# A change to a kernel

A Trainium2 kernel in raw Bass. Each change is traced through the code before it is run; then its result is given, and at the end why.

## The inputs

The reference program's inputs, by name, type and shape:

~~~text
x: float32 [64, 32, 512]
itok_B_0_7: int32 [64]
itok_B_2182_4065: int32 [64]
itok_Bx16_0_63: int32 [64, 16]
itok_B_207_1644: int32 [64]
_lenS: int32 [64]
L0_cond_W_sess: float32 [8, 32, 64]
L0_cond_b_sess: float32 [8, 64]
L0_cond_W2: float32 [64, 32]
L0_cond_b2: float32 [32]
L0_ffn_W: float32 [512, 512]
L0_ffn_b: float32 [512]
L0_ffn_Wq: float32 [256, 512]
L0_ffn_Wk: float32 [256, 512]
L0_ffn_A: float32 [8, 16, 512]
L0_ffn_Bm: float32 [8, 512, 16]
L1_cond_Wq: float32 [4096, 512]
L1_cond_Wk: float32 [1024, 512]
L1_cond_Wv: float32 [1024, 512]
L1_cond_Wo: float32 [512, 4096]
L1_cond_q_norm_w: float32 [128]
L1_cond_k_norm_w: float32 [128]
L1_cond_k_cache: float32 [64, 32, 8, 128]
L1_cond_v_cache: float32 [64, 32, 8, 128]
L1_ffn_weight: float32 [512, 512]
L1_ffn_bias: float32 [512]
L1_ffn_gate_w: float32 [8, 512]
L1_ffn_in_channel_scale: float32 [8, 512]
L1_ffn_out_channel_scale: float32 [8, 512]
~~~

## The kernel

This version passes the check below. Parts that the changes do not touch are left out, as marked.

~~~python
import math
from contextlib import ExitStack
import numpy as np
import concourse.bass as bass
from concourse import mybir
F32 = mybir.dt.float32
F32R = mybir.dt.float32r
I32 = mybir.dt.int32
ALU = mybir.AluOpType
ACT = mybir.ActivationFunctionType
AX = mybir.AxisListType
P = 128
B, S, D = 64, 32, 512
BT = P // S
NT = B // BT
DC = D // P
HID = 64
NE, DK, RANK = 8, 32, 16
HQ, HK, HD = 32, 8, 128
REP = HQ // HK
PAGES, PSIZE, NPP = 64, 32, 16
L = NPP * PSIZE
G4 = 4
# ... lines 24 to 29 stand in the diff
PI2_C = 2 * math.pi - PI2_A - PI2_B
ROUND = 12582912.0
def started(turn):
    return not (isinstance(turn, int) and turn == 0)
def split3(pe, out, lhs, rhs, start, stop):
    pe.matmul(out, lhs[0], rhs[0], start=start, stop=False)
    pe.matmul(out, lhs[0], rhs[1], start=False, stop=False)
    return pe.matmul(out, lhs[1], rhs[0], start=False, stop=stop)
def tables(nc, t, d):
    with ExitStack() as ctx:
        def sb(name, shape, dt=F32):
            return ctx.enter_context(nc.sbuf_tensor(name, shape, dt))
        def sem(name):
            return ctx.enter_context(nc.semaphore(name))
        ids_i = sb("ids_i", [P, B], I32)
        counts_i = sb("counts_i", [P, B], I32)
        table_i = sb("table_i", [P, B * NPP], I32)
        frames_i = sb("frames_i", [P, B], I32)
        cached_i = sb("cached_i", [P, B], I32)
        chan_i = sb("chan_i", [P, 1], I32)
        time_i = sb("time_i", [P, DC], I32)
        key_i = sb("key_i", [P, L], I32)
        slots = sb("slots", [P, BT])
        chan_f = sb("chan_f", [P, 1])
        ids_f = sb("ids_f", [P, B])
# ... lines 55 to 68 left out
        block = ctx.enter_context(nc.Block())
        n_loads = [0]
        @block.sync
        def _(sp):
            def everywhere(dst, src):
                return sp.dma_start(dst[:], src.rearrange("(o n) -> o n", o=1).to_broadcast([dst.shape[0], src.shape[0]]))
            everywhere(ids_i, d["ids"]).then_inc(ids_in, 16)
            for dst, src in ((counts_i, d["counts"]), (table_i, d["table"]), (frames_i, d["frames"]),
                             (cached_i, d["cached"])):
                n_loads[0] += 1
                everywhere(dst, src).then_inc(loaded, 16)
# ... lines 80 to 83 left out
            for dst, src in ((t["b2"], d["b2"]), (t["freq"], d["freq"]), (t["qw"], d["qw"]), (t["kw"], d["kw"]),
                             (t["bias0"], d["b0"])):
                everywhere(dst, src).then_inc(t["small_in"], 16)
        @block.vector
        def _(dve):
# ... lines 89 to 93 left out
            def of_tile(dst, src):
                for j in range(BT):
                    rows = slice(j * S, (j + 1) * S)
                    ins = nc.vector.tensor_copy(dst[rows, :], src[rows, :].rearrange("p (t j) -> p t j", j=BT)[:, :, j])
# ... lines 98 to 113 left out
            then(nc.vector.tensor_tensor(t["seen4"][:], slots[:].unsqueeze(1).to_broadcast([P, NT, BT]),
                                         seen[:].unsqueeze(2).to_broadcast([P, NT, BT]), ALU.mult))
# ... lines 116 to 123 left out
            for j in range(G4):
                rows = slice(j * S, (j + 1) * S)
# ... lines 126 to 130 left out
        def _(pool):
# ... lines 132 to 160 left out
def sessions(nc, t, d):
    with ExitStack() as ctx:
        def sb(name, shape, dt=F32):
            return ctx.enter_context(nc.sbuf_tensor(name, shape, dt))
        def ps(name, shape):
            return ctx.enter_context(nc.psum_tensor(name, shape, F32))
        def sem(name):
            return ctx.enter_context(nc.semaphore(name))
        xt = [sb(f"s_xt{i}", [P, D]) for i in range(2)]
        wcur = [sb(f"wcur{i}", [P, BT, HID]) for i in range(2)]
        hid = [[sb(f"hid{i}_{k}", [P, D]) for k in range(2)] for i in range(2)]
        bsel = sb("bsel", [P, NT * 2])
        ypre = sb("ypre", [P, DC, BT, S])
        psH = [[ps(f"psH{i}_{k}", [P, D]) for k in range(2)] for i in range(2)]
# ... lines 175 to 186 left out
        block = ctx.enter_context(nc.Block())
        @block.sync
        def _(sp):
# ... lines 190 to 195 left out
            sp.dma_start(t["w0"][:], d["w0"]).then_inc(t["weights_in"], 16)
            sp.dma_start(t["wqk"][:, :, 0, :], d["wq0"]).then_inc(t["weights_in"], 16)
            sp.dma_start(t["wqk"][:, :, 1, :], d["wk0"]).then_inc(t["weights_in"], 16)
            sp.dma_start(t["wa"][:], d["wa"]).then_inc(t["weights_in"], 16)
            sp.dma_start(t["bm"][:], d["bm"]).then_inc(t["weights_in"], 16)
# ... lines 201 to 204 left out
        def _(pool):
# ... lines 206 to 210 left out
            angle, turn, part = t["angle"], t["turn"], t["part"]
            pool.wait_ge(t["small_in"], 16 * t["smalls"])
            then(nc.gpsimd.tensor_tensor(angle[:], t["pos"][:].unsqueeze(2).to_broadcast([P, NT, HD // 2]),
                                         t["freq"][:].unsqueeze(1).to_broadcast([P, NT, HD // 2]), ALU.mult))
            for quarter, out in ((0.0, t["sin"]), (0.25, t["cos"])):
                then(nc.gpsimd.tensor_scalar(turn[:], angle[:], 1 / (2 * math.pi), quarter, ALU.mult, ALU.add))
                then(nc.gpsimd.tensor_scalar(turn[:], turn[:], ROUND, -ROUND, ALU.add, ALU.add))
                for n, pi2 in enumerate((PI2_A, PI2_B, PI2_C)):
                    then(nc.gpsimd.tensor_scalar(part[:], turn[:], -pi2, None, ALU.mult))
                    then(nc.gpsimd.tensor_tensor(out[:], part[:], (angle if n == 0 else out)[:], ALU.add))
# ... lines 221 to 223 left out
        def _(pe):
            def hidden(tile, u, turn):
# ... lines 226 to 229 left out
                for k in range(2):
                    mm = pe.matmul(psH[u][k][:], wcur[u][:, 2 * k:2 * k + 2, :].rearrange("p j h -> p (j h)"), xt[u][:],
                                   start=True, stop=True)
                mm.then_inc(hid_mm, 1)
            def body(tile, u, turn):
# ... lines 235 to 239 left out
                for c in range(DC):
                    for k in range(2):
                        mm = pe.matmul(psY[u][:, c, 2 * k:2 * k + 2, :], hid[u][k][:, c * P:(c + 1) * P], t["w2"][:],
                                       start=True, stop=True)
                mm.then_inc(y_mm, 1)
# ... lines 245 to 250 left out
        def _(act):
# ... lines 252 to 262 left out
        def _(dve):
            def weights(tile, u):
                if not below(tile, 2):
                    dve.wait_ge(hid_mm, tile - 1)
                dve.wait_ge(t["session_in"], 16 * (tile + 1))
                nc.vector.tensor_tensor(wcur[u][:],
                                        t["wsel"][:, bass.ds(tile, 1), :].to_broadcast([P, BT, HID]),
                                        t["seen4"][:, bass.ds(tile, 1), :].rearrange("p a j -> p (a j)").unsqueeze(2)
                                        .to_broadcast([P, BT, HID]), ALU.mult).then_inc(wcur_ready, 1)
            def body(tile, u, turn):
                if not among_last(tile, 2):
                    weights(tile + 2, u)
                dve.wait_ge(y_mm, tile + 1)
                nc.vector.tensor_tensor(ypre[:], psY[u][:],
                                        t["b2"][:].unsqueeze(1).unsqueeze(1).to_broadcast([P, DC, BT, S]),
                                        ALU.add).then_inc(ypre_ready, 1)
                dve.wait_ge(ypre_ready, tile + 1)
                nc.vector.tensor_tensor(t["yT"][:, :, bass.ds(tile * P, P)].rearrange("p c (b s) -> p c b s", s=S), ypre[:],
                                        t["tmask"][:, :, bass.ds(tile * BT, BT)].unsqueeze(3)
                                        .to_broadcast([P, DC, BT, S]), ALU.mult).then_inc(yT_ready, 1)
                dve.wait_ge(yT_ready, tile + 1)
            dve.wait_ge(bias_mm, 1)
            for i in range(2):
                half = slice(i * HID, (i + 1) * HID)
                nc.vector.tensor_copy(bsel[half, :], psB[half, :].rearrange("p (n i) -> p n i", i=2)[:, :, i])\
                    .then_inc(bias_ready, 1)
            for u in range(2):
                weights(u, u)
            pairs(dve, body)
def layer0(nc, t, d):
    with ExitStack() as ctx:
        def sb(name, shape, dt=F32):
            return ctx.enter_context(nc.sbuf_tensor(name, shape, dt))
        def ps(name, shape):
            return ctx.enter_context(nc.psum_tensor(name, shape, F32))
        def sem(name):
            return ctx.enter_context(nc.semaphore(name))
# ... lines 300 to 339 left out
        block = ctx.enter_context(nc.Block())
        @block.sync
        def _(sp):
# ... lines 343 to 357 left out
        def _(pool):
# ... lines 359 to 365 left out
            for w, ca, sa in ((t["qw"], t["cosq"], t["sinq"]), (t["kw"], t["cosk"], t["sink"])):
                w1 = w[:, 0:half].unsqueeze(1).to_broadcast([P, NT, half])
                w2 = w[:, half:HD].unsqueeze(1).to_broadcast([P, NT, half])
# ... lines 369 to 371 left out
                then(nc.gpsimd.tensor_tensor(t["part"][:], t["sin"][:], w2, ALU.mult))
                then(nc.gpsimd.tensor_scalar(sa[:, :, 0:half], t["part"][:], -1.0, None, ALU.mult))
        @block.tensor
        def _(pe):
            def x1_transposes(tile, u):
# ... lines 377 to 379 left out
                for c in range(DC):
                    mm = pe.transpose(psX[:, c, :], x1[u][:, c * P:(c + 1) * P], t["ident"][:])
                mm.then_inc(xT_mm, 1)
            def body(tile, u, turn):
# ... lines 384 to 387 left out
                for c in range(DC):
                    mm = pe.matmul(psA[:].rearrange("p e r -> p (e r)"), yt[u][:, c, :], t["wa"][:, c, :],
                                   start=(c == 0), stop=(c == DC - 1))
                mm.then_inc(qk_mm, 1)
# ... lines 392 to 401 left out
            pe.wait_ge(t["weights_in"], 16 * 5)
# ... lines 403 to 405 left out
        def _(act):
            def tile_sources(tile, u):
                if not below(tile, 2):
                    act.wait_ge(sum_mm, tile - 1)
                nc.scalar.activation(yt[u][:], t["yT"][:, :, bass.ds(tile * P, P)], ACT.Copy).then_inc(yt_ready, 1)
            def high(tile):
                act.wait_ge(xT_mm, tile + 1)
                nc.scalar.activation(t["xThi"][:, :, bass.ds(tile * P, P)], psX[:], ACT.Copy).then_inc(hi_ready, 1)
            def body(tile, u, turn):
                act.wait_ge(qk_mm, tile + 1)
                nc.scalar.activation(kk[:], psQK[:, 1, :], ACT.Copy, scale=1.0 / math.sqrt(DK)).then_inc(kk_ready, 1)
# ... lines 417 to 421 left out
                nc.scalar.activation(whT[:], psT[:], ACT.Copy).then_inc(whT_ready, 1)
# ... lines 423 to 430 left out
        def _(dve):
            def low(tile):
                dve.wait_ge(hi_ready, tile + 1)
                nc.vector.tensor_tensor(t["xTlo"][:, :, bass.ds(tile * P, P)], psX[:],
                                        t["xThi"][:, :, bass.ds(tile * P, P)].bitcast(F32),
                                        ALU.subtract).then_inc(lo_ready, 1)
# ... lines 437 to 442 left out
            def body(tile, u, turn):
# ... lines 444 to 454 left out
                nc.vector.tensor_tensor(wh[:], psA[:], wn[:].unsqueeze(2).to_broadcast([P, NE, RANK]),
# ... lines 456 to 464 left out
def projections(nc, t, d):
    NQ, NKC = HQ * HD // D, HK * HD // D
    NG = NQ + 2 * NKC
    U = 4
    with ExitStack() as ctx:
        def sb(name, shape, dt=F32):
            return ctx.enter_context(nc.sbuf_tensor(name, shape, dt))
        def ps(name, shape):
            return ctx.enter_context(nc.psum_tensor(name, shape, F32))
        def sem(name):
            return ctx.enter_context(nc.semaphore(name))
# ... lines 476 to 503 left out
        block = ctx.enter_context(nc.Block())
# ... lines 505 to 508 left out
        def _(sp):
# ... lines 510 to 543 left out
        def _(pool):
            nc.gpsimd.memset(eps[:], EPS).then_inc(eps_ready, 1)
            def body(turn, u):
# ... lines 547 to 553 left out
                nc.gpsimd.tensor_tensor(turned[u][:], straight[u % 2][:],
                                        rstd[:, u, :].unsqueeze(2).to_broadcast([P, G4, HD]), ALU.mult)\
# ... lines 556 to 562 left out
        def _(pe):
            def transposes(m, i):
# ... lines 565 to 567 left out
                for h in range(G4):
                    mm = pe.transpose(psTr[i % 2][:, h, :, :].rearrange("p j s -> p (j s)"),
                                      turned[i % U][:, h, :], t["ident"][:])
                mm.then_inc(heads_mm, 1)
            def chunk(g, w, heads):
                pe.wait_ge(wlo_ready, g + 1)
                for tile in range(NT):
                    n = g * NT + tile
                    if heads and not is_first(n, U):
                        pe.wait_ge(parts_ready, n - 3)
                    if not heads:
                        pe.wait_ge(stage_ready, n - 3)
                    cols = slice(tile * P, (tile + 1) * P)
                    for c in range(DC):
                        mm = split3(pe, psP[tile % U][:].rearrange("p h n -> p (h n)"),
                                    (t["xThi"][:, c, cols], t["xTlo"][:, c, cols]),
                                    (whi[w][:, c, :], wlo[w][:, c, :]), c == 0, c == DC - 1)
                    mm.then_inc(proj_mm, 1)
                    if heads and not is_first(n, 2):
# ... lines 587 to 597 left out
        def _(act):
            def weights(g, w, turn):
                act.wait_ge(w_in[w], 16 * (turn + 1))
                if started(turn):
                    act.wait_ge(proj_mm, (g - 1) * NT)
                nc.scalar.activation(whi[w][:], wraw[w][:], ACT.Copy).then_inc(whi_ready, 1)
# ... lines 604 to 613 left out
            def copy_out(turn, u):
# ... lines 615 to 618 left out
                nc.scalar.activation(stage[u % 2][:].rearrange("p j h s -> p h j s"), psTr[u % 2][:], ACT.Copy)\
                    .then_inc(stage_ready, 1)
            def chunk(g, w, turn0, peel):
                weights(g + 1, 1 - w, turn0 + w)
# ... lines 623 to 632 left out
            weights(0, 0, 0)
# ... lines 634 to 640 left out
            weights(NG - 1, 1, NG // 2 - 1)
            with act.Fori(NN // U, NG * NT // U) as turn:
                for u in range(U):
# ... lines 644 to 646 left out
                    nc.scalar.activation(stage[u % 2][:].rearrange("p j h s -> p (j h s)"),
                                         psP[u][:].rearrange("p h n -> p (h n)"), ACT.Copy)\
                        .then_inc(stage_ready, 1)
        @block.vector
        def _(dve):
            def weights(g, w):
                dve.wait_ge(whi_ready, g + 1)
                nc.vector.tensor_tensor(wlo[w][:], wraw[w][:], whi[w][:].bitcast(F32), ALU.subtract)\
                    .then_inc(wlo_ready, 1)
            def norms(turn, u, tile, cos, sin):
# ... lines 657 to 662 left out
                c = cos[:, bass.ds(tile, 1), :].to_broadcast([P, G4, HD])
                s = sin[:, bass.ds(tile, 1), :].to_broadcast([P, G4, HD])
# ... lines 665 to 668 left out
            def chunk(g, w, cos, sin, peel=False):
                weights(g + 1, 1 - w)
# ... lines 671 to 676 left out
            weights(0, 0)
# ... lines 678 to 684 left out
            weights(NG - 1, 1)
def attention(nc, t, d):
    ROWS = REP * S
    NH = HK
# ... lines 689 to 697 left out
    HW = W // 2
    with ExitStack() as ctx:
        def sb(name, shape, dt=F32):
            return ctx.enter_context(nc.sbuf_tensor(name, shape, dt))
        def ps(name, shape):
            return ctx.enter_context(nc.psum_tensor(name, shape, F32))
        def sem(name):
            return ctx.enter_context(nc.semaphore(name))
# ... lines 706 to 750 left out
        block = ctx.enter_context(nc.Block())
        def zero(x, n=1):
            return isinstance(x, int) and x < n
# ... lines 754 to 759 left out
        def _(sp):
# ... lines 761 to 772 left out
                    sp.dma_start(kst[i][:, k, :, :].rearrange("p h n -> p (h n)"),
                                 d["kT"][bass.ds(page, 1), :, :].rearrange("a p n -> (a p) n")).then_inc(k_in[i], 16)
                sp.dma_start(kst[i][:, NPP, :, :].rearrange("p h n -> p (h n)"),
                             d["kTn"][bass.ds(b, 1), :, :].rearrange("a p n -> (a p) n")).then_inc(k_in[i], 16)
                if not early:
                    sp.wait_ge(qlo_ready, b - 1)
                sp.dma_start(qst[i][:], d["qT"][bass.ds(b, 1), :, :].rearrange("a p n -> (a p) n")).then_inc(q_in[i], 16)
            def new_values(g, j):
                b = g * BT + j
                if not zero(b):
                    sp.wait_ge(pv_mm, b * NH)
                src = d["vn"].rearrange("(b s) (q h n) -> h b s q n", s=S, q=HK // G4, h=G4)
                for h in range(G4):
                    sp.dma_start(vnew[h * S:(h + 1) * S, :, h, :],
                                 src[h, bass.ds(b, 1), :, :, :].rearrange("a s q n -> (a s) q n")).then_inc(vnew_in, 16)
            batch(0, 0, True)
            batch(0, 1, True)
            sp.wait_ge(zeroed, 1)
            new_values(0, 0)
            batch(0, 2)
            new_values(0, 1)
            batch(0, 3)
            new_values(0, 2)
            with sp.Fori(1, NG) as g:
                for j in range(BT):
# ... lines 798 to 803 stand in the diff
            copied = pool.alloc_register("copied")
            pool.reg_mov(copied, 0)
            def values(g, j, early=False):
                b, i = g * BT + j, j % 2
                if not early:
                    pool.wait_ge(pv_mm, b * NH - NH)
                nc.gpsimd.tensor_copy(rows[i][:], t["vrows"][:, bass.ds(b, 1), :].rearrange("p a c -> p (a c)"))\
                    .then_inc(rows_ready, 1)
                pool.reg_add(copied, copied, 1)
                pool.wait_ge(zeroed, 1)
                pool.wait_ge(rows_ready, copied)
                gather(i, 0)
            def gather(i, c):
                nc.gpsimd.indirect_dma_start(vst[i][:, c, :], None, d["v"],
                                             bass.IndirectOffsetOnAxis(rows[i][:, c:c + 1], 0)).then_inc(v_in[i], 16)
            def low(g, l):
                m, i, h = g * STEPS + l, l // NH % 2, l % NH
                pool.wait_ge(khi_ready, m + 1)
                nc.gpsimd.tensor_tensor(klo[:, h, :].rearrange("p (k n) -> p k n", n=PSIZE), kst[i][:, :, h, :],
                                        khi[:, h, :].rearrange("p (k n) -> p k n", n=PSIZE).bitcast(F32), ALU.subtract)\
                    .then_inc(klo_ready, 1)
            values(0, 0, True)
            for c in range(1, CH):
                gather(0, c)
            for l in range(SPLIT):
# ... lines 829 to 832 left out
            def group(g, last):
                for l in range(STEPS):
                    if l + SPLIT < STEPS or not last:
                        low(g, l + SPLIT)
                    if (l // NH + 1 < BT or not last) and not zero(g * STEPS + l, NH):
# ... lines 838 to 843 left out
        def _(pe):
            def scores(g, l):
                m, i, h = g * STEPS + l, l // NH % 2, l % NH
                if not zero(m, 2):
                    pe.wait_ge(s_ready, m - 1)
                if l % G4 == G4 - 1 and not zero(m, G4):
# ... lines 850 to 853 left out
                qs = slice(h * ROWS, (h + 1) * ROWS)
                for k in range(2):
                    ks = slice(k * HW, (k + 1) * HW)
                    mm = split3(pe, psS[l % 2][:, k, 0:HW], (qhi[i][:, qs], qlo[i][:, qs]),
                                (khi[:, h, ks], klo[:, h, ks]), True, True)
                mm.then_inc(s_mm, 1)
            def transposes(g, l, last=False):
                m = g * STEPS + l
                pe.wait_ge(p_ready, m + 1)
                if not zero(m, 2):
                    pe.wait_ge(pT_ready, m - 1)
                for c in range(CH):
                    mm = pe.transpose(psT[l % 2][:, c * P:(c + 1) * P], p_sb[:, l % NH, c * P:(c + 1) * P], t["ident"][:])
                mm.then_inc(pT_mm, 1)
# ... lines 868 to 872 left out
            def products(g, l):
# ... lines 874 to 879 left out
                if l % G4 == 0 and not zero(quad, 2):
                    pe.wait_ge(oT_ready, quad - 1)
                pe.wait_ge(pT_ready, m + 1)
                for c in range(CH):
                    mm = pe.matmul(out[:, l % G4, :], vst[i][:, c, h * HD:(h + 1) * HD], pT[l % 4][:, c * P:(c + 1) * P],
                                   start=(l % G4 == 0 and c == 0), stop=False, skip_group_check=True)
                if l % G4 == G4 - 1:
# ... lines 887 to 889 left out
                    for k in range(G4):
                        mm = pe.matmul(out[:, k, :], vnew[:, h // G4, k, :], pTn[l // G4 % 2][:],
                                       start=False, stop=(k == G4 - 1), skip_group_check=True)
                mm.then_inc(pv_mm, 1)
# ... lines 894 to 906 left out
        def _(act):
            def queries(g, j):
                b, i = g * BT + j, j % 2
                act.wait_ge(q_in[i], 16 * (g * (BT // 2) + j // 2 + 1))
                if not zero(b, 2):
                    act.wait_ge(s_mm, b * NH - NH)
                nc.scalar.activation(qhi[i][:], qst[i][:], ACT.Copy).then_inc(qhi_ready, 1)
            def high(g, l):
# ... lines 915 to 917 left out
                if not zero(m, NH):
                    act.wait_ge(s_mm, m - NH + 1)
                nc.scalar.activation(khi[:, h, :].rearrange("p (k n) -> p k n", n=PSIZE), kst[i][:, :, h, :], ACT.Copy)\
# ... lines 921 to 926 left out
            def probs_out(g, l):
                m = g * STEPS + l
                act.wait_ge(pT_mm, m + 1)
                if not zero(m, 4):
                    act.wait_ge(pv_mm, m - 3)
                nc.scalar.activation(pT[l % 4][:], psT[l % 2][:], ACT.Copy).then_inc(pT_ready, 1)
                if l % G4 == G4 - 1:
                    quad = g * QUADS + l // G4
                    act.wait_ge(pTn_mm, quad + 1)
                    if not zero(quad, 2):
                        act.wait_ge(pv_mm, (quad - 1) * G4)
                    nc.scalar.activation(pTn[l // G4 % 2][:], psN, ACT.Copy).then_inc(pTn_ready, 1)
# ... lines 939 to 946 left out
            def group(g, last):
                for l in range(STEPS):
# ... lines 949 to 956 left out
                    if l % G4 == 1 and not zero(g * STEPS + l, G4):
# ... lines 958 to 971 left out
        def _(dve):
            def queries(g, j):
                b, i = g * BT + j, j % 2
                dve.wait_ge(qhi_ready, b + 1)
                nc.vector.tensor_tensor(qlo[i][:], qst[i][:], qhi[i][:].bitcast(F32), ALU.subtract).then_inc(qlo_ready, 1)
                if not zero(b, 2):
# ... lines 978 to 980 left out
            def scores_done(g, l):
# ... lines 982 to 984 left out
                if not zero(m, NH):
# ... lines 986 to 1004 left out
            def output(g, q):
                quad = g * QUADS + q
                dve.wait_ge(pv_mm, (quad + 1) * G4)
                if not zero(quad, 2):
# ... lines 1009 to 1011 left out
            nc.vector.memset(mask[1][:, L:W], 0.0).then_inc(mask_ready, 1)
            queries(0, 0)
            for l in range(AHEAD):
                if l > 1:
                    norm(0, l - 2)
                    norm_new(0, l - 2)
                scores_done(0, l)
                least(0, l)
            def group(g, last):
                for l in range(STEPS):
                    ahead = l + AHEAD < STEPS or not last
                    if l + AHEAD - 2 < STEPS or not last:
                        norm(g, l + AHEAD - 2)
                        if ahead:
                            scores_done(g, l + AHEAD)
                        norm_new(g, l + AHEAD - 2)
                    if ahead:
                        least(g, l + AHEAD)
                    if l % G4 == 0 and not zero(g * STEPS + l):
                        output(g, l // G4 - 1)
                    if l % NH == 1 and (l // NH + 1 < BT or not last):
                        queries(g, l // NH + 1)
            groups(dve, group)
            output(NG - 1, QUADS - 1)
def output_ffn(nc, t, d):
# ... lines 1037 to 1043 stand in the diff
        def ps(name, shape):
            return ctx.enter_context(nc.psum_tensor(name, shape, F32))
# ... lines 1046 to 1053 stand in the diff
        gate = sb("gate", [P, DC, NE])
        in_sc = sb("in_sc", [NE, D])
        out_sc = sb("out_sc", [NE, D])
        bias1 = sb("bias1", [P, D])
        att = sb("att", [P, D])
        attT = sb("attT", [P, DC * P])
        zhi = sb("zhi", [P, DC * P], F32R)
        zlo = sb("zlo", [P, DC * P], F32R)
        rneg = sb("rneg", [P, 1])
        rex = sb("rex", [P, NE])
        rsum = sb("rsum", [P, 1])
        rrec = sb("rrec", [P, 1])
        route = sb("route", [P, NE])
        routeT = sb("routeT", [NE, P])
        x1b = sb("x1b", [P, D])
        psW = [ps(f"psW{i}", [P, D]) for i in range(2)]
        psF = ps("psF", [P, D])
# ... lines 1071 to 1076 stand in the diff
        sign_ready = sem("o_sign_ready")
        oT_high = sem("o_oT_high")
        oT_low = sem("o_oT_low")
        wo_mm = sem("o_wo_mm")
        att_ready = sem("o_att_ready")
        attT_mm = sem("o_attT_mm")
        attT_ready = sem("o_attT_ready")
        logit_mm = sem("o_logit_mm")
        rneg_ready = sem("o_rneg_ready")
        rex_ready = sem("o_rex_ready")
        rrec_ready = sem("o_rrec_ready")
        route_ready = sem("o_route_ready")
        routeT_mm = sem("o_routeT_mm")
        routeT_ready = sem("o_routeT_ready")
        in_mm = sem("o_in_mm")
        z_ready = sem("o_z_ready")
        zhi_ready = sem("o_zhi_ready")
        zlo_ready = sem("o_zlo_ready")
        out_mm = sem("o_out_mm")
        osc_ready = sem("o_osc_ready")
        ffn_mm = sem("o_ffn_mm")
        scaled = sem("o_scaled")
        biased = sem("o_biased")
        fin_ready = sem("o_fin_ready")
        x1_in = sem("o_x1_in")
# ... lines 1102 to 1108 stand in the diff
            body(0, 0)
            body(1, 1)
            with eng.Fori(1, NT // 2) as pair:
                for u in range(2):
                    body(pair * 2 + u, u)
        @block.sync
        def _(sp):
            def raw_heads(tile, i):
# ... lines 1117 to 1136 stand in the diff
                sp.dma_start(x1b[:], d["wb"][:, c, :]).then_inc(wb_in, 16)
            sp.wait_ge(sign_ready, 2 * DC)
            def body(tile, u):
                for i in range(2):
                    sp.wait_ge(oT_low, tile * PARTS + 2 * i + 2)
                    raw_heads(tile + 1, i)
                if not zero(tile):
                    sp.wait_ge(fin_ready, tile)
                    sp.dma_start(d["out"][bass.ds((tile - 1) * P, P), :], att[:]).then_inc(fin_out, 16)
                sp.dma_start(x1b[:], d["x1"][bass.ds(tile * P, P), :]).then_inc(x1_in, 16)
            body(0, 0)
            with sp.Fori(1, NT - 1) as tile:
                body(tile, 0)
            sp.wait_ge(fin_ready, NT - 1)
            sp.dma_start(d["out"][(NT - 2) * P:(NT - 1) * P, :], att[:]).then_inc(fin_out, 16)
            sp.dma_start(x1b[:], d["x1"][(NT - 1) * P:NT * P, :]).then_inc(x1_in, 16)
            sp.wait_ge(fin_ready, NT)
            sp.dma_start(d["out"][(NT - 1) * P:NT * P, :], att[:]).then_inc(fin_out, 16)
            sp.wait_ge(fin_out, 16 * NT)
        @block.gpsimd
        def _(pool):
            pool.wait_ge(weights_in, 16 * 4)
            def add(tile):
                pool.wait_ge(scaled, tile + 1)
                nc.gpsimd.tensor_tensor(att[:], att[:], bias1[:], ALU.add).then_inc(biased, 1)
                pool.wait_ge(biased, tile + 1)
                pool.wait_ge(x1_in, 16 * (tile + 1))
                nc.gpsimd.tensor_tensor(att[:], att[:], x1b[:], ALU.add).then_inc(fin_ready, 1)
            add(0)
            with pool.Fori(1, NT) as tile:
                add(tile)
        @block.tensor
        def _(pe):
            def product(tile, u, k):
                if k % 4 == 0:
# ... lines 1172 to 1180 stand in the diff
                if k == 1:
                    pe.wait_ge(att_ready, tile + 1)
                    if not zero(tile):
                        pe.wait_ge(osc_ready, tile)
                    for c in range(DC):
                        mm = pe.transpose(psF[:, c * P:(c + 1) * P], att[:, c * P:(c + 1) * P], t["ident"][:])
                    mm.then_inc(attT_mm, 1)
                if k == 3:
                    pe.wait_ge(attT_ready, tile + 1)
                    for c in range(DC):
                        mm = pe.matmul(psF[:, 0:NE], attT[:, c * P:(c + 1) * P], gate[:, c, :],
                                       start=(c == 0), stop=(c == DC - 1))
                    mm.then_inc(logit_mm, 1)
                if k == 6:
                    pe.wait_ge(route_ready, tile + 1)
                    pe.transpose(psF[0:NE, 0:P], route[:], t["ident"][:]).then_inc(routeT_mm, 1)
                if k == 8:
                    pe.wait_ge(routeT_ready, tile + 1)
                    for c in range(DC):
                        mm = pe.matmul(psF[:, c * P:(c + 1) * P], in_sc[:, c * P:(c + 1) * P], routeT[:],
                                       start=True, stop=True)
                    mm.then_inc(in_mm, 1)
                if k == 11:
                    pe.wait_ge(zlo_ready, tile + 1)
                    pe.matmul(psF[:], routeT[:], out_sc[:], start=True, stop=True).then_inc(out_mm, 1)
                    if not zero(tile):
                        pe.wait_ge(scaled, tile)
                    for c in range(DC):
# ... lines 1209 to 1215 stand in the diff
            pe.wait_ge(sign_ready, 2 * DC)
            def body(tile, u):
                for k in range(16):
                    product(tile, u, k)
                    ffn(tile - 1, k)
            body(1, 1)
            with pe.Fori(1, NT // 2) as pair:
                for u in range(2):
                    body(pair * 2 + u, u)
            for k in range(12):
# ... lines 1226 to 1239 stand in the diff
                for j in range(BT):
                    ins = nc.scalar.activation(oThi[:, q * HP:(q + 1) * HP, j * S:(j + 1) * S], src[:, j, :, :], ACT.Copy)
                ins.then_inc(oT_high, 1)
            def ffn(tile, u, k):
                if k == 0:
                    act.wait_ge(wo_mm, (tile + 1) * PARTS)
                    if not zero(tile):
                        act.wait_ge(fin_out, 16 * tile)
                    nc.scalar.activation(att[:], psW[u][:], ACT.Copy).then_inc(att_ready, 1)
                if k == 1:
                    act.wait_ge(attT_mm, tile + 1)
                    if not zero(tile):
                        act.wait_ge(zlo_ready, tile)
                    nc.scalar.activation(attT[:], psF[:], ACT.Copy).then_inc(attT_ready, 1)
                if k == 2:
                    act.wait_ge(rneg_ready, tile + 1)
                    nc.scalar.activation(rex[:], psF[:, 0:NE], ACT.Exp, bias=rneg[:, 0:1], accum_out=rsum[:, 0:1])\
                        .then_inc(rex_ready, 1)
                if k == 3:
                    act.wait_ge(routeT_mm, tile + 1)
                    nc.scalar.activation(routeT[:], psF[0:NE, 0:P], ACT.Copy).then_inc(routeT_ready, 1)
                if k == 4:
                    act.wait_ge(z_ready, tile + 1)
                    if not zero(tile):
                        act.wait_ge(ffn_mm, tile)
                    nc.scalar.activation(zhi[:], attT[:], ACT.Copy).then_inc(zhi_ready, 1)
                if k == 5:
                    act.wait_ge(out_mm, tile + 1)
                    nc.scalar.activation(att[:], psF[:], ACT.Copy).then_inc(osc_ready, 1)
# ... lines 1269 to 1274 stand in the diff
                for k in range(6):
                    ffn(tile, u, k)
                    for q in range(PARTS):
                        if after[q] == k and not (isinstance(tile, int) and tile >= NT - 2):
                            high(tile + 2, u, q)
            body(0, 0)
            body(1, 1)
            with act.Fori(1, NT // 2 - 1) as pair:
                for u in range(2):
                    body(pair * 2 + u, u)
            body(NT - 2, 0)
# ... lines 1286 to 1297 stand in the diff
                src = raw[i][:].rearrange("p (j h s) -> p j h s", j=BT, s=S)[:, :, (q % 2) * HP:(q % 2 + 1) * HP, :]
                for j in range(BT):
                    at = (slice(None), slice(q * HP, (q + 1) * HP), slice(j * S, (j + 1) * S))
                    ins = nc.vector.tensor_tensor(oTlo[at], src[:, j, :, :], oThi[at].bitcast(F32), ALU.subtract)
# ... lines 1302 to 1307 stand in the diff
                dve.wait_ge(sign_ready, 2 * c + 1)
                nc.vector.scalar_tensor_tensor(out=wb[:, c, :], in0=x1b[:], scalar=0.0, in1=att[:],
                                               op0=ALU.is_gt, op1=ALU.subtract).then_inc(sign_ready, 1)
                dve.wait_ge(sign_ready, 2 * c + 2)
            for q in range(PARTS):
                low(1, q)
            def ffn(tile, k):
                if k == 2:
                    dve.wait_ge(logit_mm, tile + 1)
                    nc.vector.tensor_reduce(rneg[:], psF[:, 0:NE], AX.X, ALU.max, negate=True).then_inc(rneg_ready, 1)
                    dve.wait_ge(rex_ready, tile + 1)
                    nc.vector.reciprocal(rrec[:], rsum[:]).then_inc(rrec_ready, 1)
                    dve.wait_ge(rrec_ready, tile + 1)
                    nc.vector.tensor_scalar(route[:], rex[:], rrec[:, 0:1], None, ALU.mult).then_inc(route_ready, 1)
                if k == 3:
                    dve.wait_ge(in_mm, tile + 1)
                    nc.vector.tensor_tensor(attT[:], psF[:], attT[:], ALU.mult).then_inc(z_ready, 1)
                if k == 4:
                    dve.wait_ge(zhi_ready, tile + 1)
                    nc.vector.tensor_tensor(zlo[:], attT[:], zhi[:].bitcast(F32), ALU.subtract).then_inc(zlo_ready, 1)
                if k == 5:
                    dve.wait_ge(ffn_mm, tile + 1)
                    dve.wait_ge(osc_ready, tile + 1)
                    nc.vector.tensor_tensor(att[:], psZ[:], att[:], ALU.mult).then_inc(scaled, 1)
            after = {0: 2, 1: 3, 2: 4, 3: 5}
            def body(tile, u):
                for k in range(2, 6):
                    ffn(tile, k)
                    for q in range(PARTS):
# ... lines 1337 to 1345 left out
def adaln_ffn_program(nc, d):
    with ExitStack() as ctx:
        def sb(name, shape, dt=F32):
            return ctx.enter_context(nc.sbuf_tensor(name, shape, dt))
# ... lines 1350 to 1355 left out
        with ExitStack() as early:
            def sbe(name, shape, dt=F32):
                return early.enter_context(nc.sbuf_tensor(name, shape, dt))
# ... lines 1359 to 1362 left out
            with ExitStack() as first:
                def sbf(name, shape, dt=F32):
                    return first.enter_context(nc.sbuf_tensor(name, shape, dt))
                t["w2"] = sbf("w2", [P, 2 * S])
                t["b2"] = sbf("b2", [P, S])
                t["bs"] = sbf("bs", [8, 2, HID])
                t["bias0"] = sbf("bias0", [P, D])
                t["freq"] = sbf("freq", [P, HD // 2])
                t["qw"] = sbf("qw", [P, HD])
                t["kw"] = sbf("kw", [P, HD])
                t["onehot"] = sbf("onehot", [8, B])
                t["wrows"] = sbf("wrows", [P, NT], I32)
                t["wsel"] = sbf("wsel", [P, NT, HID])
                t["seen4"] = sbf("seen4", [P, NT, BT])
                t["tmask"] = sbf("tmask", [P, DC, B])
                t["pos"] = sbf("pos", [P, NT])
                for name in ("angle", "turn", "part", "sin", "cos"):
                    t[name] = sbf(name, [P, NT, HD // 2])
                t["yT"] = sbf("yT", [P, DC, B * S])
                t["w0"] = sbf("w0", [P, DC, D])
                t["wqk"] = sbf("wqk", [P, DC, 2, NE * DK])
                t["wa"] = sbf("wa", [P, DC, NE * RANK])
                t["bm"] = sbf("bm", [NE * RANK, D])
                t["small_in"] = first.enter_context(nc.semaphore("small_in"))
                t["smalls"] = 9
                t["session_in"] = first.enter_context(nc.semaphore("session_in"))
                t["weights_in"] = first.enter_context(nc.semaphore("weights_in"))
                tables(nc, t, d)
# ... lines 1391 to 1396 stand in the diff
    import concourse.bacc as bacc
    from concourse.bass_utils import run_bass_kernel_spmd
    def flat(name, shape):
        return np.asarray(inputs[name]).reshape(shape)
    def by_chunk(w):
        w = np.asarray(w)
        return w.T.reshape(-1, P, w.shape[0]).transpose(1, 0, 2)
    wqkv = np.concatenate([np.asarray(inputs[f"L1_cond_{n}"]) for n in ("Wq", "Wk", "Wv")])
    freq = (1.0 / np.float32(THETA) ** (np.arange(0, HD, 2, dtype=np.float32) / np.float32(HD))).astype(np.float32)
    arrays = {
        "x": flat("x", (B * S, D)),
        "ids": flat("itok_B_0_7", (B,)),
        "frames": flat("itok_B_2182_4065", (B,)),
        "table": flat("itok_Bx16_0_63", (B * NPP,)),
        "cached": flat("itok_B_207_1644", (B,)),
        "counts": flat("_lenS", (B,)),
        "freq": freq,
        "w_sess": flat("L0_cond_W_sess", (8 * S, HID)),
        "b_sess": flat("L0_cond_b_sess", (8, HID)),
        "w2": flat("L0_cond_W2", (HID, S)),
        "b2": flat("L0_cond_b2", (S,)),
        "w0": by_chunk(inputs["L0_ffn_W"]),
        "b0": flat("L0_ffn_b", (D,)),
        "wq0": by_chunk(inputs["L0_ffn_Wq"]),
# ... lines 1421 to 1428 left out
        "wo": flat("L1_cond_Wo", (D, HQ, HD)).transpose(2, 1, 0),
        "wb": by_chunk(inputs["L1_ffn_weight"]),
        "b1": flat("L1_ffn_bias", (D,)),
        "gate": by_chunk(inputs["L1_ffn_gate_w"]),
        "in_sc": flat("L1_ffn_in_channel_scale", (NE, D)),
        "out_sc": flat("L1_ffn_out_channel_scale", (NE, D)),
# ... lines 1435 to 1439 left out
    for name, shape in (("x1", (B * S, D)), ("qT", (B, HD, HQ * S)), ("kTn", (B, HD, HK * S)),
                        ("vn", (B * S, HK * HD)), ("oT", (B, HD, HQ * S))):
# ... lines 1442 to 1446 left out
~~~

## The check

Each version is built for the chip and then run in the instruction-level simulator with its race detector on. The run must end, and the outputs must be finite and agree with the reference within bounds. A version can fail by a data race, a semaphore race, a deadlock, NaN or inf, wrong values, a read of memory that it has not written, or a refusal by the build. The simulator fills memory that was never written with NaN and refuses most reads of bytes that still belong to an earlier tile.

## Change 1, to the kernel above

~~~diff
--- before.py
+++ after.py
@@ -24,6 +24,7 @@
 THETA, EPS = 10000.0, 1e-6
 SCALE = 1.0 / math.sqrt(HD)
 MASKED = -1e30
+WO_PIECE = 4
 BIG = 3e38
 PI2_A = 6.28125
 PI2_B = 4058 / 2**21
@@ -798,6 +799,10 @@
                     batch(g, j)
                     new_values(g, j - 1)
             new_values(NG, -1)
+            for k in range(HQ // 2 // WO_PIECE):
+                heads = slice(k * WO_PIECE, (k + 1) * WO_PIECE)
+                sp.dma_start(t["wo_first"][:, heads, :].rearrange("p h n -> p (h n)"),
+                             d["wo"][:, heads, :].rearrange("p h n -> p (h n)")).then_inc(t["wo_first_in"], 16)
         @block.gpsimd
         def _(pool):
             nc.gpsimd.memset(vnew[:], 0.0).then_inc(zeroed, 1)
@@ -1037,7 +1042,7 @@
     PARTS = 4
     HP = HQ // PARTS
     HR = HQ // 2
-    WR = 4
+    WR = WO_PIECE
     with ExitStack() as ctx:
         def sb(name, shape, dt=F32):
             return ctx.enter_context(nc.sbuf_tensor(name, shape, dt))
@@ -1046,8 +1051,10 @@
         def sem(name):
             return ctx.enter_context(nc.semaphore(name))
         wohi = sb("wohi", [P, HQ, D], F32R)
-        wolo = sb("wolo", [P, HQ, D], F32R)
-        raw = [sb(f"raw{i}", [P, WR * D]) for i in range(2)]
+        place = [t["wo_first_at"], nc.sbuf_base]
+        wo = [t["wo_first"], sb("wo_second", [P, HQ // 2, D])]
+        wolo = [nc.alloc_sbuf_tensor_at(f"wolo{i}", [P, HQ // 2, D], F32R, offset=place[i]) for i in range(2)]
+        raw = [sb(f"raw{i}", [P, HR * P]) for i in range(2)]
         oThi = sb("oThi", [P, HQ, P], F32R)
         oTlo = sb("oTlo", [P, HQ, P], F32R)
         wb = sb("wb", [P, DC, D], F32R)
@@ -1071,6 +1078,7 @@
         psZ = ps("psZ", [P, D])
         weights_in = sem("o_weights_in")
         raw_in = [sem(f"o_raw_in{i}") for i in range(2)]
+        wo_in = sem("o_wo_in")
         wo_high = sem("o_wo_high")
         wo_low = sem("o_wo_low")
         wb_in = sem("o_wb_in")
@@ -1102,7 +1110,11 @@
         fin_out = sem("o_fin_out")
         block = ctx.enter_context(nc.Block())
         NW = HQ // WR
-        RAW0 = 16 * NW // 2
+        NH2 = NW // 2
+        def piece(k):
+            i, at = k // NH2, slice(k % NH2 * WR, (k % NH2 + 1) * WR)
+            return [w[:, part, :].rearrange("p h n -> p (h n)")
+                    for w, part in ((wo[i], at), (wohi, slice(k * WR, (k + 1) * WR)), (wolo[i], at))]
         def zero(x, n=1):
             return isinstance(x, int) and x < n
         def tiles(eng, body):
@@ -1117,20 +1129,16 @@
                 src = d["oT"].rearrange("(t j) p (q n) -> t q p j n", j=BT, q=2)
                 sp.dma_start(raw[i][:].rearrange("p (j n) -> p j n", j=BT),
                              src[bass.ds(tile, 1), i, :, :, :].rearrange("a p j n -> (a p) j n")).then_inc(raw_in[i], 16)
-            for k in range(NW):
-                if k >= 2:
-                    sp.wait_ge(wo_low, k - 1)
-                sp.dma_start(raw[k % 2][:].rearrange("p (h n) -> p h n", n=D), d["wo"][:, k * WR:(k + 1) * WR, :])\
-                    .then_inc(raw_in[k % 2], 16)
-                if k == 1:
-                    sp.dma_start(gate[:], d["gate"]).then_inc(weights_in, 16)
-                    sp.dma_start(in_sc[:], d["in_sc"]).then_inc(weights_in, 16)
-                    sp.dma_start(out_sc[:], d["out_sc"]).then_inc(weights_in, 16)
-                    sp.dma_start(bias1[:], d["b1"].rearrange("(o n) -> o n", o=1).to_broadcast([P, D]))\
-                        .then_inc(weights_in, 16)
             for i in range(2):
-                sp.wait_ge(wo_low, NW - 1 + i)
                 raw_heads(0, i)
+            for k in range(NH2, NW):
+                sp.dma_start(piece(k)[0], d["wo"][:, k * WR:(k + 1) * WR, :].rearrange("p h n -> p (h n)"))\
+                    .then_inc(wo_in, 16)
+            sp.dma_start(gate[:], d["gate"]).then_inc(weights_in, 16)
+            sp.dma_start(in_sc[:], d["in_sc"]).then_inc(weights_in, 16)
+            sp.dma_start(out_sc[:], d["out_sc"]).then_inc(weights_in, 16)
+            sp.dma_start(bias1[:], d["b1"].rearrange("(o n) -> o n", o=1).to_broadcast([P, D]))\
+                .then_inc(weights_in, 16)
             for c in range(DC):
                 if c:
                     sp.wait_ge(sign_ready, 2 * c)
@@ -1172,9 +1180,11 @@
                     pe.wait_ge(oT_low, tile * PARTS + k // 4 + 1)
                 if k == 0 and not zero(tile, 2):
                     pe.wait_ge(att_ready, tile - 1)
+                if zero(tile) and k % (WR // 2) == 0:
+                    pe.wait_ge(wo_low, k // (WR // 2) + 1)
                 for h in (2 * k, 2 * k + 1):
-                    mm = split3(pe, psW[u][:], (oThi[:, h, :], oTlo[:, h, :]), (wohi[:, h, :], wolo[:, h, :]),
-                                h == 0, h == HQ - 1)
+                    mm = split3(pe, psW[u][:], (oThi[:, h, :], oTlo[:, h, :]),
+                                (wohi[:, h, :], wolo[h // HR][:, h % HR, :]), h == 0, h == HQ - 1)
                 if k % 4 == 3:
                     mm.then_inc(wo_mm, 1)
             def ffn(tile, k):
@@ -1209,7 +1219,6 @@
                         pe.matmul(psZ[:], zhi[:, c * P:(c + 1) * P], wb[:, c, :], start=(c == 0), stop=False)
                         mm = pe.matmul(psZ[:], zlo[:, c * P:(c + 1) * P], wb[:, c, :], start=False, stop=(c == DC - 1))
                     mm.then_inc(ffn_mm, 1)
-            pe.wait_ge(wo_low, NW)
             for k in range(16):
                 product(0, 0, k)
             pe.wait_ge(weights_in, 16 * 4)
@@ -1226,14 +1235,17 @@
                 ffn(NT - 1, k)
         @block.scalar
         def _(act):
-            for k in range(NW):
-                act.wait_ge(raw_in[k % 2], 16 * (k // 2 + 1))
-                nc.scalar.activation(wohi[:, k * WR:(k + 1) * WR, :].rearrange("p h n -> p (h n)"), raw[k % 2][:],
-                                     ACT.Copy).then_inc(wo_high, 1)
+            def weights(k):
+                if k < NH2:
+                    act.wait_ge(t["wo_first_in"], 16 * (k + 1))
+                else:
+                    act.wait_ge(wo_in, 16 * (k - NH2 + 1))
+                src, high_part, _ = piece(k)
+                nc.scalar.activation(high_part, src, ACT.Copy).then_inc(wo_high, 1)
             def high(tile, u, q):
                 i = q // 2
                 if q % 2 == 0:
-                    act.wait_ge(raw_in[i], RAW0 + 16 * (tile + 1))
+                    act.wait_ge(raw_in[i], 16 * (tile + 1))
                 if not zero(tile):
                     act.wait_ge(wo_mm, (tile - 1) * PARTS + q + 1)
                 src = raw[i][:].rearrange("p (j h s) -> p j h s", j=BT, s=S)[:, :, (q % 2) * HP:(q % 2 + 1) * HP, :]
@@ -1269,6 +1281,8 @@
             after = {0: 1, 1: 3, 2: 4, 3: 5}
             for q in range(PARTS):
                 high(0, 0, q)
+                for k in range(q * NW // PARTS, (q + 1) * NW // PARTS):
+                    weights(k)
             for q in range(PARTS):
                 high(1, 1, q)
             def body(tile, u):
@@ -1286,12 +1300,10 @@
             body(NT - 1, 1)
         @block.vector
         def _(dve):
-            for k in range(NW):
+            def weights(k):
                 dve.wait_ge(wo_high, k + 1)
-                part = slice(k * WR, (k + 1) * WR)
-                nc.vector.tensor_tensor(wolo[:, part, :].rearrange("p h n -> p (h n)"), raw[k % 2][:],
-                                        wohi[:, part, :].rearrange("p h n -> p (h n)").bitcast(F32), ALU.subtract)\
-                    .then_inc(wo_low, 1)
+                src, high_part, low_part = piece(k)
+                nc.vector.tensor_tensor(low_part, src, high_part.bitcast(F32), ALU.subtract).then_inc(wo_low, 1)
             def low(tile, q):
                 i = q // 2
                 dve.wait_ge(oT_high, tile * PARTS + q + 1)
@@ -1302,6 +1314,8 @@
                 ins.then_inc(oT_low, 1)
             for q in range(PARTS):
                 low(0, q)
+                for k in range(q * NW // PARTS, (q + 1) * NW // PARTS):
+                    weights(k)
             for c in range(DC):
                 dve.wait_ge(wb_in, 16 * (c + 1))
                 nc.vector.tensor_scalar(att[:], x1b[:], 0.0, None, ALU.is_lt).then_inc(sign_ready, 1)
@@ -1391,6 +1405,9 @@
                 sessions(nc, t, d)
                 layer0(nc, t, d)
             projections(nc, t, d)
+        t["wo_first_at"] = nc.sbuf_base
+        t["wo_first"] = sb("wo_first", [P, HQ // 2, D])
+        t["wo_first_in"] = ctx.enter_context(nc.semaphore("wo_first_in"))
         attention(nc, t, d)
         output_ffn(nc, t, d)
 def kernel(**inputs):
~~~

### Trace

1. The diff, in order.
 - `WO_PIECE = 4` is new and `WR = WO_PIECE` keeps its value.
 - The tail of attention's sync stream gains 4 loads into `t["wo_first"]`, each adding 16 to `wo_first_in`.
 - `wolo` becomes two tensors placed by offset on `wo_first` and on `wo_second`; `raw` becomes `[P, HR * P]`.
 - `wo_in` and `piece(k)` are new, and `RAW0` goes.
 - Sync drops the wo loop and its `wo_low` waits, issues `raw_heads(0, i)` first, then 4 wo pieces, then the small weights.
 - PE swaps one `wo_low` wait for piecewise waits.
 - ScalarE and VectorE interleave `weights(k)` with tile 0's `high` and `low`.
 - The program allocates `wo_first` before attention.

2. Shapes. HR = 16, NW = 8, NH2 = 4. `raw` was 4·512 = 2048 elements and is 16·128 = 2048 now. `piece(0)` is `wo[0][:,0:4]`, `wohi[:,0:4]`, `wolo[0][:,0:4]`; `piece(3)` takes 12:16; `piece(4)` is `wo[1][:,0:4]`, `wohi[:,16:20]`; `piece(7)` is `wo[1][:,12:16]`, `wohi[:,28:32]`. PE reads `wolo[h // HR][:, h % HR, :]`: h=15 gives wolo[0] row 15, h=16 gives wolo[1] row 0. The indices agree.

3. Space. In output_ffn, wohi + wolo was 64 + 64 KiB per partition; it is now wohi 64, wo_first 32, wo_second 32, and the two wolo lie on the last two. No growth there. Attention grows by 32 KiB. Its printed buffers (two kst near 17 KiB, khi, klo and p_sb near 17 each, two vst of 16, the q buffers near 24, pT 8, vnew 4) come to roughly 160 KiB, so 32 more is near 192 of about 208. The allocation lines 706 to 750 are left out, so the total cannot be formed; this stays a risk without a finding.

4. Do the two names overlay exactly? `place` is built after `wohi` and before `sb("wo_second", ...)`, so `nc.sbuf_base` is read just before that tensor is taken; likewise `t["wo_first_at"] = nc.sbuf_base` stands directly above `wo_first`. Rounding of the base inside the allocator is not printed. If the offsets match, piece k of wo and of wolo are the same bytes, and no other tensor is hit.

5. Is the overlay safe in time? DVE computes `low_part = src - high_part`, with output equal to in0 address by address. VectorE's warning on overlap concerns partial overlap with two read ports on one tensor; this is a `tensor_tensor` with identical addresses. The other reader of src is the activation; DVE waits `wo_high` at k+1, the increment attached to that activation, before overwriting. PE reads only after `wo_low`. Every byte of wolo is written under its own name before PE's read.

6. PE waits. `if zero(tile) and k % (WR // 2) == 0` with WR // 2 = 2: k=0 uses heads 0..3 over k=0,1 and waits wo_low ≥ 1; k=8 uses heads 16..19, waits ≥ 5; k=14 waits ≥ 8. Tile 1 and later come after that on the same queue, so removing `wait_ge(wo_low, NW)` loses nothing for wolo. wohi piece k precedes wolo piece k through wo_high.

7. Deadlock check at start. Sync issues two raw loads, four wo pieces and the small weights with no wait. ScalarE: high(0,0,0) waits raw_in[0] ≥ 16, then weights 0,1; q=1: weights 2,3; q=2: raw_in[1] ≥ 16, weights 4,5 at wo_in ≥ 16 and 32; q=3: 48 and 64. DVE: low(0,q) after oT_high q+1, then weights 2q and 2q+1 after wo_high. Both engines use the same order. DVE then runs the sign loop, fed by sync's wb loads. Sync's body(0) needs oT_low 2 and 4, already met, and loads raw for tile 1, bringing raw_in to 32; high(1,1,q) waits 32 and wo_mm q+1, which PE gives from wo_low 2, 4, 6, 8. No cycle appears.

8. Removed waits on raw: `wo_low` guarded reuse of raw by wo pieces, which no longer enter raw. Reuse by tile 1 waits `oT_low` 2i+2, after both ScalarE and DVE have read raw[i]. `raw_in` now counts only heads: 16·(tile+1) is 16 at tile 0, 32 at tile 1, 256 at tile 15, one load in flight per semaphore.

9. Does `att` still have an order between the sign loop and ffn(0)? ScalarE writes att after high(1,...), which needs raw_in ≥ 32, and sync issues that load only after `sp.wait_ge(sign_ready, 2 * DC)`. Ordered.

10. Shared counters: can another increment meet a prefix wait? `wo_in` receives four loads with nothing between them, and ScalarE waits `16 * (k - NH2 + 1)`; `wo_first_in` likewise. The Trainium skill states that two DMAs in flight on one semaphore can fill a count before the first has landed, and that completion is not FIFO per issuing engine. So on the chip wo_in ≥ 16 does not prove piece 4 has landed. This is a real weakness by the code.

11. Does that fail this check? The printed passing code has a prefix wait of the same form: `dve.wait_ge(t["session_in"], 16 * (tile + 1))`, for `wsel` held whole over all tiles. Its producers are in left-out lines and may be serialised, so it is only weak evidence of tolerance. Other printed streams use a semaphore per slot (`raw_in[i]`, `k_in[i]`, `w_in[w]`). The suspicion is not closed by a printed line. On `wo_in`, only the 64 total at the last piece is unambiguous.

12. Attention tail. The wo_first bytes follow the release of `early`, and attention's block starts after projections. Nothing else in attention names wo_first. Loads may remain in flight past the block; ScalarE waits `t["wo_first_in"]` in the next, just as sessions loads `t["w0"]` on `weights_in` for layer0. The sources and destinations merge contiguous h and n, with 128 partitions outermost.

13. Operands: activation F32 to F32R, and tensor_tensor F32 minus F32 bitcast to F32R, are the former forms. Two more semaphores are taken.

14. Weighing. Data dependences, overlay order, counts and progress all hold on the printed lines. The riskiest new access is the DVE write of wolo over wo, closed by `dve.wait_ge(wo_high, k + 1)`. The open danger is the prefix waits on `wo_in` and `wo_first_in`, a semaphore race if the detector treats loads of one queue as unordered; attention's space comes after that. The forecast leans to a pass, with the semaphore race as the main alternative.

Verdict before the run: it passes the check (chance of passing: 60 in 100).

### Result

The version failed with a semaphore race.

~~~text
SemaphoreRace: Activation (I-10938) waits for semaphore $191 o_wo_in >= 16, which can be met by SP (I-10257) (incremented it to 16) and also by SP (I-10260) (incremented it to 64): on hardware the wait may pass after either.
~~~

## Trying a fix

Step 10 found it: `weights(4)` waits `o_wo_in` >= 16; SP I-10257 brings the count to 16, I-10260 to 64, the fourth piece's load. The repair must count all four loads, and the patch does likewise on `wo_first_in`; waiting for 64 needs no further semaphores.

~~~diff
--- before.py
+++ after.py
@@ -1238,7 +1238,7 @@
             def weights(k):
                 if k < NH2:
-                    act.wait_ge(t["wo_first_in"], 16 * (k + 1))
+                    act.wait_ge(t["wo_first_in"], 16 * NH2)
                 else:
-                    act.wait_ge(wo_in, 16 * (k - NH2 + 1))
+                    act.wait_ge(wo_in, 16 * NH2)
                 src, high_part, _ = piece(k)
                 nc.scalar.activation(high_part, src, ACT.Copy).then_inc(wo_high, 1)
~~~

Each semaphore receives four loads of 16, so a wait for 64 counts every increment and leaves none that could meet it instead. All eight loads are issued without waiting for ScalarE's weights, so the higher counts bring no deadlock. Prefetch, overlay and piecewise conversion remain. No space or semaphore is added. The remaining risk is a second fault hidden by the first, such as a race in the overlay or in left-out lines. Chance of passing: 87 in 100.

The patched version passed the check.

The run confirms that whole-total waits pass this check; it was not run on a chip. The patch cures the fault but orders more than needed: ScalarE starts piece 4 only after pieces 5 to 7 have landed too. The cause's "must count all four loads" is too strong, since one semaphore per load, each waited for at 16, would also do. The run did not test the `wo_first_in` hunk alone.

## Why change 1 failed

The Trainium skill's page "DMA: Bandwidth & Descriptors" gives the rule: each engine posts its own steps, so loads in flight on one semaphore can fill each other's count. Before the change, `sp.wait_ge(wo_low, k - 1)` kept one load in flight per `raw_in[k % 2]`.

A chip could be harmed (not run): ScalarE could convert stale bytes, and a late load could land on `wolo`, which shares those bytes.

The trace in hindsight. Step 10 found the fault, quoted the wait and the rule, and called it "a real weakness by the code". Step 11 then weakened it with `dve.wait_ge(t["session_in"], 16 * (tile + 1))`, whose producers are not printed, so it could show no tolerance. Step 14 leaned to a pass although no line had closed the suspicion. Its claim that overlay order and counts hold was false, and step 5 had judged the overlay safe from the activation, the DVE write and PE's read, without asking whether the load had fully landed before `wolo` is written over it.

Step 8 was incomplete: it treated the removed wait only as a guard on the bytes of `raw`. Load 2 waited for `wo_low` 1, which follows ScalarE's wait for load 0, so the old prefix waits were sound. The new loop has nothing in its place; the patched version waits for the total instead.

Printed lines showed the safe forms: `pe.wait_ge(t["weights_in"], 16 * 5)` and `pool.wait_ge(weights_in, 16 * 4)` wait for whole totals, and the `raw_in` loads for tile 1 and later are gated by `oT_low`.

To carry over. When a change removes waits between DMAs that share a semaphore, or adds such DMAs, check every wait below the total: unless the loads that the wait counts are already known to have landed, or each load that the wait does not count is ordered after that wait, or after the increments that the wait counts, give each load its own semaphore or wait for the total.
